# A change to a kernel

A Trainium2 kernel in raw Bass. Each change is traced through the code before it is run; then its result is given, and at the end why.

## The inputs

From the reference program:

~~~python
kernel_name = 'mk_gnn_resnorm_d1_gnn_r16_9d0d69'
_drawn_inputs = setup_inputs
def setup_inputs(seed: int=0):
    np.random.seed(seed)
    _w = jnp.asarray
    def _rec_inputs():
        import jax
        import jax.numpy as jnp
        _gk = jax.random.key(seed)
        x = -0.0003713 + 1 * jax.random.normal(jax.random.fold_in(_gk, 1), (6250, 256), jnp.float32)
        src = jax.random.randint(jax.random.fold_in(_gk, 2), (100000,), 0, 6250, jnp.int32)
        dst = jax.random.randint(jax.random.fold_in(_gk, 3), (100000,), 0, 6250, jnp.int32)
        _o = jnp.argsort(dst, stable=True)
        src = src[_o]
        dst = dst[_o]
        return (x, src, dst)
    x, src, dst = _rec_inputs()
    def _L0_gnn_setup():
        import jax, jax.numpy as jnp
        import numpy as np
        N_NODES = 3125
        def _gcn_layer(h_in, W, b, src, dst, norm_edge, n_nodes):
            h = h_in @ W
            msg = h[src] * norm_edge[:, None]
            agg = jax.ops.segment_sum(msg, dst, num_segments=n_nodes)
            return agg + b
        key = jax.random.key(seed)
        ks = jax.random.split(key, 8)
        n, c_in, c_out = (N_NODES, 256, 256)
        hid = 2 * c_out
        E = 50000
        x = jax.random.normal(ks[0], (n, c_in), dtype=jnp.float32)
        edge_index = jax.random.randint(ks[1], (2, E), 0, n, dtype=jnp.int64)
        def glorot(k, fan_in, fan_out):
            s = jnp.sqrt(6.0 / (fan_in + fan_out)).astype(jnp.float32)
            return jax.random.uniform(k, (fan_in, fan_out), jnp.float32, -s, s)
        return {'x': x, 'edge_index': edge_index, 'W1': glorot(ks[2], c_in, hid), 'b1': jnp.zeros((hid,), jnp.float32), 'W2': glorot(ks[3], hid, hid), 'b2': jnp.zeros((hid,), jnp.float32), 'W3': glorot(ks[4], hid, c_out), 'b3': jnp.zeros((c_out,), jnp.float32)}
    _L0_gnn_all = _L0_gnn_setup()
    _L0_gnn_in = {k: v for k, v in _L0_gnn_all.items() if k in ('W1', 'b1', 'W2', 'b2', 'W3', 'b3')}
    del _L0_gnn_all
    return {'x': x, 'src': src, 'dst': dst, 'L0_gnn_W1': _L0_gnn_in['W1'], 'L0_gnn_b1': _L0_gnn_in['b1'], 'L0_gnn_W2': _L0_gnn_in['W2'], 'L0_gnn_b2': _L0_gnn_in['b2'], 'L0_gnn_W3': _L0_gnn_in['W3'], 'L0_gnn_b3': _L0_gnn_in['b3']}
def setup_inputs(seed=0):
    import zlib
    import numpy as np
    out = dict(_drawn_inputs(seed))
    spreads = {'L0_gnn_b1': (0.0, 0.267), 'L0_gnn_b2': (0.0, 0.1), 'L0_gnn_b3': (0.0, 0.1)}
    factors = {'L0_gnn_W1': 8.0}
    for name, (base, spread) in spreads.items():
        noise = np.random.default_rng([zlib.crc32(name.encode()), seed]).standard_normal(out[name].shape)
        drawn = base * np.exp(spread * noise) if base else spread * noise
        out[name] = jnp.asarray(drawn.astype(out[name].dtype))
    for name, factor in factors.items():
        out[name] = (out[name] * factor).astype(out[name].dtype)
    return out
~~~

## The kernel

This version passes the check below. Parts that the changes do not touch are left out, as marked.

~~~python
from contextlib import ExitStack
import concourse.bass as bass
from concourse import mybir
from concourse.alu_op_type import AluOpType as ALU
F32 = mybir.dt.float32
BF16 = mybir.dt.bfloat16
I32 = mybir.dt.int32
ACT = mybir.ActivationFunctionType
AX = mybir.AxisListType
P = 128
SLOTS = 18
FRONT = 9
GROUPS = [range(0, 1), range(1, 3), range(3, 6), range(6, 9), range(9, 12), range(12, 15), range(15, 18)]
SURE = 16
ORDER = [*range(0, SURE - 1), *range(SURE, SLOTS), SURE - 1]
HOT_DVE = 29
HOT_ACT = 4
HOT = HOT_DVE + HOT_ACT
LAST_PLACES = [(3, 5, 9), (3, 5, 5), (5, 9, 12)]
BIG = 1 << 20
LN_EPS = 1e-5
def gnn_program(nc, x, src, dst, W1, b1, W2, b2, W3, b3, out):
    N, C = x.shape
    E = src.shape[0]
    HID = W1.shape[1]
    T = -(-N // P)
    LAST = N - (T - 1) * P
    CH = -(-E // P)
    RA = -(-CH // P)
    COLS = RA * P
    WHOLE = E // P
    REST = E - WHOLE * P
    SWEEP = -(-CH // SLOTS)
    LATE = (T - 1) * P
    KC, KH = C // P, HID // P
    WIDTH = [C, HID, C]
    HSTEPS = -(-CH // (2 * HOT))
    XG = 7
    XSTEPS = T // XG
    X_BY = [(0, 1), (0, 2), (1, 1), (0, 3), (1, 2), (0, 4), (1, 3)]
# ... lines 41 to 43 left out
    ctx = ExitStack()
    with ctx:
        def sb(name, shape, dt=F32):
            return ctx.enter_context(nc.sbuf_tensor(name, shape, dt))
        def sem(name):
            return ctx.enter_context(nc.semaphore(name))
        table = [nc.dram_tensor(f"table{i}", (T * P, w), F32).ap() for i, w in enumerate(WIDTH)]
        raw_src = sb("raw_src", [P, RA, P], I32)
        raw_dst = sb("raw_dst", [P, RA, P], I32)
        raw_next = sb("raw_next", [P, RA, P], I32)
        srcT = sb("srcT", [P, COLS], I32)
        dstT = sb("dstT", [P, COLS], I32)
        lo = sb("lo", [P, COLS], BF16)
        hi = sb("hi", [P, COLS], BF16)
        rows = sb("rows", [P, SLOTS, HID])
        dst_f = rows[:, 0:2, :].rearrange("p a b -> p (a b)")[:, 0:COLS]
        src_f = rows[:, 2:4, :].rearrange("p a b -> p (a b)")[:, 0:COLS]
        lo_i = rows[:, 4:6, :].rearrange("p a b -> p (a b)")[:, 0:COLS].bitcast(I32)
        hi_i = rows[:, 6:8, :].rearrange("p a b -> p (a b)")[:, 0:COLS].bitcast(I32)
        steps = rows[:, 8:12, :].rearrange("p a b -> p (a b)")[:, 0:P * HOT_DVE // 2].bitcast(BF16).rearrange(
            "p (j c) -> p j c", j=P)
        viol = rows[:, 12:14, :].rearrange("p a b -> p (a b)")[:, 0:COLS]
        late_hot = rows[:, 0:3, :].rearrange("p a b -> p (a b)")[:, 0:P * SLOTS // 2].bitcast(BF16).rearrange(
            "p (k j) -> p k j", j=P)
        first_hot = rows[:, 3:6, :].rearrange("p a b -> p (a b)")[:, 0:P * SLOTS // 2].bitcast(BF16).rearrange(
            "p (k j) -> p k j", j=P)
        before = rows[:, 14, 0:(T + 1) * RA].rearrange("p (t a) -> p t a", a=RA)
        few = sb("few", [P, P], I32)
        ids = sb("ids", [P, T * P], I32)
        row_i = sb("row_i", [P, 1], I32)
        row_f = sb("row_f", [P, 1])
        ident = sb("ident", [P, P])
        ones = sb("ones", [P, P])
        zeros = sb("zeros", [P, P], BF16)
        steps_f = sb("steps_f", [P, P], BF16)
        hot_v = [sb(f"hot_v{i}", [P, P + T, HOT_DVE], BF16) for i in range(2)]
        hot_a = [sb(f"hot_a{i}", [P, HOT_ACT, P + T], BF16) for i in range(2)]
        away = sb("away", [P, 2, HOT_ACT, P + T], BF16)
        deg = sb("deg", [P, T])
        root = sb("root", [P, T])
        dinv = sb("dinv", [P, T])
        ends = sb("ends", [P, RA])
        firsts = sb("firsts", [P, T + 1])
        counts = sb("counts", [P, T + 2])
        ctl = sb("ctl", [1, T + 2])
# ... lines 89 to 95 left out
        keep = sb("keep", [P, SLOTS], I32)
        above = sb("above", [P, 2, SLOTS], I32)
        early_src = sb("early_src", [P, SLOTS], I32)
        early_dst = sb("early_dst", [P, SLOTS], I32)
        late = sb("late", [P, P])
# ... lines 101 to 106 left out
        eps = sb("eps", [P, 1])
        xs = sb("xs", [P, T, C])
        idx = sb("idx", [P, SLOTS], I32)
        sel = sb("sel", [P, SLOTS, P])
        acc = sb("acc", [P, HID])
        agg = sb("agg", [P, HID])
        aggT = sb("aggT", [P, HID])
# ... lines 114 to 123 left out
        ps_acc = ctx.enter_context(nc.psum_tensor("ps_acc", [P, HID], F32))
        ps_T = ctx.enter_context(nc.psum_tensor("ps_T", [P, HID], F32))
        ps_h = ctx.enter_context(nc.psum_tensor("ps_h", [P, 512], F32))
        ps_o = ctx.enter_context(nc.psum_tensor("ps_o", [P, HID], F32))
        ps_e = [ctx.enter_context(nc.psum_tensor(f"ps_e{i}", [P, 512], F32)) for i in range(2)]
        ps_d = ctx.enter_context(nc.psum_tensor("ps_d", [P, 512], F32))
        assert KH == 4
        hidden_banks = [b[:, 0:P] for b in (ps_h, ps_d, ps_e[0], ps_e[1])]
        cleared = sem("cleared")
        dst_in = sem("dst_in")
        next_in = sem("next_in")
        src_in = sem("src_in")
        dst_float = sem("dst_float")
        src_float = sem("src_float")
        src_turned = sem("src_turned")
        src_kept = sem("src_kept")
# ... lines 140 to 146 left out
        iota_done = sem("iota_done")
        ident_done = sem("ident_done")
        dve = sem("dve")
        edge_turned = sem("edge_turned")
        edge_kept = sem("edge_kept")
        hot_made_v = sem("hot_made_v")
        hot_made_a = sem("hot_made_a")
        hot_used = sem("hot_used")
# ... lines 155 to 157 left out
        root_done = sem("root_done")
        control_done = sem("control_done")
        dinv_done = sem("dinv_done")
        late_made = sem("late_made")
        late_summed = sem("late_summed")
        x_scaled = [sem("x_scaled_v"), sem("x_scaled_a")]
        table0_out = sem("table0_out")
# ... lines 165 to 167 left out
        front_idx = sem("front_idx")
        back_idx = sem("back_idx")
        front_ready = sem("front_ready")
        back_ready = sem("back_ready")
        landed = [sem(f"landed{g}") for g in range(len(GROUPS))]
        opened = sem("opened")
        front_used = sem("front_used")
        window_done = sem("window_done")
        sum_taken = sem("sum_taken")
# ... lines 177 to 195 left out
        def nth(phase, t):
            return phase * T + t
        def nth_window(phase, t, per, w):
            return (phase * T + t) * per + w
        @block.sync
        def _(sp):
# ... lines 202 to 222 left out
                sp.dma_start(xs[:, lo_t:lo_t + n, :],
                             x[lo_t * P:(lo_t + n) * P, :].rearrange("(t p) c -> p t c", p=P)).then_inc(x_in, 16)
            sp.dma_start(xs[0:LAST, T - 1, :], x[(T - 1) * P:N, :]).then_inc(x_in, 16)
            for g in range(XSTEPS):
                by, nth_of = X_BY[g]
                sp.wait_ge(x_scaled[by], nth_of)
                sp.dma_start(table[0][g * XG * P:(g + 1) * XG * P, :].rearrange("(t p) c -> p t c", p=P),
# ... lines 230 to 280 left out
        def _(pool):
            nc.gpsimd.iota(few[:, :], pattern=[[1, P]], base=0, channel_multiplier=0).then_inc(iota_done, 1)
            nc.gpsimd.iota(row_i[:, :], pattern=[[0, 1]], base=0, channel_multiplier=1).then_inc(iota_done, 1)
            nc.gpsimd.iota(ids[:, :], pattern=[[1, T * P]], base=0, channel_multiplier=0).then_inc(iota_done, 1)
            def gather(phase, k, nodes=T * P):
                g = next(i for i, s in enumerate(GROUPS) if k in s)
                pool.indirect_dma_start(
                    out=rows[:, k, 0:WIDTH[phase]], out_offset=None, in_=table[phase][0:nodes, :],
                    in_offset=bass.IndirectOffsetOnAxis(ap=idx[:, k:k + 1], axis=0)).then_inc(landed[g], 16)
            def gather_if(need, phase, k, at_least):
                g = next(i for i, s in enumerate(GROUPS) if k in s)
# ... lines 292 to 295 left out
            def window(phase, v, need, nodes=T * P):
                pool.wait_ge(front_idx, v + 1)
                pool.sem_inc(pool_step, 1)
                if need is None:
                    gather(phase, 0, nodes)
                else:
                    gather_if(need, phase, 0, SLOTS)
                for k in range(1, FRONT):
                    gather(phase, k, nodes)
                pool.wait_ge(back_idx, v + 1)
                pool.sem_inc(pool_step, 1)
                for k in range(FRONT, SLOTS):
                    if need is None or k < SURE:
                        gather(phase, k, nodes)
                    else:
                        gather_if(need, phase, k, k)
            def one_window():
                for phase in range(3):
                    if phase == 0:
                        pool.wait_ge(table0_out, 16 * XSTEPS)
                        pool.sem_inc(pool_step, 1)
                        window(phase, 0, None)
                    else:
                        pool.wait_ge(stored, 16 * (T * phase - 1))
                        pool.sem_inc(pool_step, 1)
                        window(phase, nth(phase, 0), None, LATE)
                        pool.wait_ge(stored, 16 * T * phase)
                        pool.sem_inc(pool_step, 1)
                    with pool.Fori(1, T) as t:
                        need = pool.value_load(need_i[0:1, bass.ds(t, 1)], min_val=0, max_val=99)
                        window(phase, nth(phase, t), need)
            def sweeps():
                for phase in range(3):
                    if phase == 0:
                        pool.wait_ge(table0_out, 16 * XSTEPS)
                    else:
                        pool.wait_ge(stored, 16 * T * phase)
                    pool.sem_inc(pool_step, 1)
                    with pool.Fori(0, T) as t:
                        with pool.Fori(0, SWEEP) as w:
                            window(phase, nth_window(phase, t, SWEEP, w), None)
            pool.wait_ge(control_done, 1)
            general = pool.value_load(general_i[0:1, 0:1], min_val=0, max_val=1)
            with pool.If(general == 0):
# ... lines 340 to 343 left out
        def _(v_):
            v = nc.vector
            done = [0]
            def step(ins):
                done[0] += 1
                ins.then_inc(dve, 1)
                v_.wait_ge(dve, done[0])
# ... lines 351 to 360 left out
            step(v.tensor_copy(steps_f[:, :], few[:, :]))
            v.tensor_copy(steps[:, :, :], steps_f[:, :].unsqueeze(2).broadcast_to([P, P, HOT_DVE])).then_inc(steps_done, 1)
            v_.wait_ge(dst_in, 16 * 3)
            v.tensor_copy(dst_f, raw_dst[:, :, :].rearrange("p a b -> p (a b)")).then_inc(dst_float, 1)
            for a in range(RA):
                v_.wait_ge(edge_turned, a + 1)
                v.tensor_copy(dstT[:, a * P:(a + 1) * P], ps_e[a % 2][:, 0:P]).then_inc(edge_kept, 1)
            v_.wait_ge(edge_kept, RA)
            v.tensor_scalar(lo_i, dstT[:, :], P - 1, None, ALU.bitwise_and).then_inc(split_i, 1)
            step(v.tensor_scalar(hi_i, dstT[:, :], P.bit_length() - 1, None, ALU.arith_shift_right))
            v.tensor_copy(hi[:, :], hi_i).then_inc(split_done, 1)
            v_.wait_ge(split_done, 2)
            v_.wait_ge(steps_done, 1)
            with v_.Fori(0, HSTEPS) as i:
                for b in range(2):
                    v_.wait_ge(hot_used, 2 * i + b + 1)
                    c0 = (2 * i + b) * HOT
                    v.tensor_tensor(hot_v[b][:, 0:P, :], steps[:, :, :],
# ... lines 379 to 384 left out
            v_.wait_ge(root_done, 1)
            v.reciprocal(dinv[:, :], root[:, :]).then_inc(dinv_done, 1)
            v_.wait_ge(dinv_done, 1)
            v_.wait_ge(x_in, 16 * (XSTEPS + 1))
            for g in range(XSTEPS):
                if X_BY[g][0] == 0:
                    t0 = g * XG
                    v.tensor_tensor(xs[:, t0:t0 + XG, :], xs[:, t0:t0 + XG, :],
                                    dinv[:, t0:t0 + XG].unsqueeze(2).broadcast_to([P, XG, C]),
                                    ALU.mult).then_inc(x_scaled[0], 1)
            v_.wait_ge(next_in, 16 * 3)
            v.tensor_scalar(firsts[:, :], few[:, 0:T + 1], float(P), None, ALU.mult)
            step(v.tensor_copy(ends[:, :], raw_next[:, :, P - 2]))
            step(v.tensor_tensor(before, ends[:, :].unsqueeze(1).broadcast_to([P, T + 1, RA]),
                                 firsts[:, :].unsqueeze(2).broadcast_to([P, T + 1, RA]), ALU.is_lt))
            step(v.tensor_reduce(counts[:, 0:T + 1], before, AX.X, ALU.add))
            step(v.tensor_tensor(viol, raw_dst[:, :, :].rearrange("p a b -> p (a b)"),
                                 raw_next[:, :, :].rearrange("p a b -> p (a b)"), ALU.is_gt))
            v.tensor_reduce(counts[:, T + 1:T + 2], viol, AX.X, ALU.add).then_inc(counts_in, 1)
            v_.wait_ge(counts_done, 1)
            step(v.tensor_copy(ctl[:, :], ps_T[0:1, 0:T + 2]))
# ... lines 406 to 415 left out
            v.tensor_copy(slot0_i[:, 1:T + 1], moved[:, :])
            v.memset(slot0_i[:, 0:1], 0).then_inc(control_done, 1)
            v_.wait_ge(control_done, 1)
            v_.wait_ge(iota_done, 3)
            v_.wait_ge(src_kept, RA)
            v.tensor_tensor(late_hot, ids[:, LATE:LATE + P].unsqueeze(1).broadcast_to([P, SLOTS, P]),
                            srcT[:, 0:SLOTS].unsqueeze(2).broadcast_to([P, SLOTS, P]), ALU.is_equal)
            v.tensor_tensor(first_hot, few[:, :].unsqueeze(1).broadcast_to([P, SLOTS, P]),
                            dstT[:, 0:SLOTS].unsqueeze(2).broadcast_to([P, SLOTS, P]), ALU.is_equal).then_inc(late_made, 1)
            v.tensor_scalar(keep[:, :], srcT[:, 0:SLOTS], LATE, None, ALU.is_lt)
            step(v.tensor_scalar(above[:, 0, :], dstT[:, 0:SLOTS], 1, None, ALU.add))
            v.tensor_tensor(early_src[:, :], srcT[:, 0:SLOTS], keep[:, :], ALU.mult)
            step(v.tensor_tensor(above[:, 1, :], above[:, 0, :], keep[:, :], ALU.mult))
            step(v.tensor_scalar(early_dst[:, :], above[:, 1, :], 1, None, ALU.subtract))
            v_.wait_ge(late_summed, 1)
            v.tensor_copy(late[:, :], ps_d[:, 0:P])
            def prepare(n, t, base, part):
                if part == 0:
                    v_.wait_ge(front_used, n + 1)
                else:
                    v_.wait_ge(opened, n + 1)
                k = part * FRONT
                v.tensor_copy(idx[:, k:k + FRONT], srcT[:, bass.ds(base + k, FRONT)]).then_inc((front_idx, back_idx)[part], 1)
                v.tensor_tensor(sel[:, k:k + FRONT, :],
                                ids[:, bass.ds(t * P, P)].unsqueeze(1).broadcast_to([P, FRONT, P]),
                                dstT[:, bass.ds(base + k, FRONT)].unsqueeze(2).broadcast_to([P, FRONT, P]),
                                ALU.is_equal).then_inc((front_ready, back_ready)[part], 1)
            def prepare_early(n, part):
                if part == 0:
                    v_.wait_ge(front_used, n + 1)
                else:
                    v_.wait_ge(window_done, n)
                k = part * FRONT
                v.tensor_copy(idx[:, k:k + FRONT], early_src[:, k:k + FRONT]).then_inc((front_idx, back_idx)[part], 1)
                v.tensor_tensor(sel[:, k:k + FRONT, :], few[:, :].unsqueeze(1).broadcast_to([P, FRONT, P]),
                                early_dst[:, k:k + FRONT].unsqueeze(2).broadcast_to([P, FRONT, P]),
                                ALU.is_equal).then_inc((front_ready, back_ready)[part], 1)
            def take_sum(phase, n, tile, first):
                v_.wait_ge(window_done, n + 1)
                if first:
                    v_.wait_ge(own_in, 16 * (tile + 1))
                w = WIDTH[phase]
                v.tensor_tensor(acc[:, 0:w], ps_acc[:, 0:w], acc[:, 0:w], ALU.add).then_inc(sum_taken, 1)
            def finish(t, taken):
                v_.wait_ge(sum_taken, taken)
                v.scalar_tensor_tensor(y1[:, :], acc[:, 0:C], dinv[:, bass.ds(t, 1)], b3b[:, :], ALU.mult, ALU.add).then_inc(acc_used, 1)
                v_.wait_ge(acc_used, nth(2, t) + 2)
                v_.wait_ge(res_in, 16 * (t + 1))
                v.scalar_tensor_tensor(y2[:, :], y1[:, :], 0.0, res[:, :], ALU.max, ALU.add).then_inc(y_step, 1)
                v_.wait_ge(y_step, 2 * t + 1)
                v.bn_stats(stats[:, :], y2[:, :]).then_inc(y_step, 1)
                v_.wait_ge(y_step, 2 * t + 2)
                v_.sem_inc(dve_step, 1)
                v.bn_aggr(mv[:, :], stats[:, :]).then_inc(var_ready, 1)
                v_.wait_ge(sd_ready, t + 1)
                v.reciprocal(rstd[:, :], sd[:, :]).then_inc(var_ready, 1)
                v_.wait_ge(var_ready, 2 * t + 2)
                v_.wait_ge(y3_free, t + 1)
                v.tensor_scalar(y3[:, :], y2[:, :], mv[:, 0:1], rstd[:, 0:1], ALU.subtract, ALU.mult).then_inc(y_ready, 1)
            def base_of(t):
                return v_.value_load(base_i[0:1, bass.ds(t, 1)], min_val=0, max_val=CH - 1)
            def one_window():
                prepare(0, 0, 0, 0)
                prepare(0, 0, 0, 1)
                for phase in range(3):
                    with v_.Fori(1, T) as t:
                        n = nth(phase, t)
                        base = base_of(t)
                        prepare(n, t, base, 0)
                        take_sum(phase, n - 1, n - 1, True)
                        prepare(n, t, base, 1)
                        if phase == 2:
                            finish(t - 1, n + 1)
                    n = nth(phase, T)
                    if phase < 2:
                        prepare_early(n, 0)
                    take_sum(phase, n - 1, n - 1, True)
                    if phase < 2:
                        prepare_early(n, 1)
                    if phase == 2:
                        finish(T - 1, n + 1)
            def sweeps():
                for phase in range(3):
                    with v_.Fori(0, T) as t:
                        tile = nth(phase, t)
                        def one(w, first):
                            n = nth_window(phase, t, SWEEP, w)
                            prepare(n, t, w * SLOTS, 0)
                            prepare(n, t, w * SLOTS, 1)
                            v_.wait_ge(sum_taken, n + 1)
                            take_sum(phase, n, tile, first)
                        one(0, True)
                        with v_.Fori(1, SWEEP) as w:
                            one(w, False)
                        if phase == 2:
                            finish(t, (tile + 1) * SWEEP + 1)
            general = v_.value_load(general_i[0:1, 0:1], min_val=0, max_val=1)
            with v_.If(general == 0):
                one_window()
# ... lines 515 to 517 left out
        def _(act):
            act.wait_ge(src_in, 16 * 3)
            nc.scalar.activation(src_f, raw_src[:, :, :].rearrange("p a b -> p (a b)"), ACT.Copy).then_inc(src_float, 1)
            act.wait_ge(split_i, 1)
            nc.scalar.activation(lo[:, :], lo_i, ACT.Copy).then_inc(split_done, 1)
            act.wait_ge(next_in, 16 * 3)
            act.dma_start(w1[:, :, :], W1.rearrange("(k p) n -> p k n", p=P)).then_inc(weights_in, 16)
            act.dma_start(w2[:, :, :], W2.rearrange("(k p) n -> p k n", p=P)).then_inc(weights_in, 16)
            act.dma_start(w3[:, :, :], W3.rearrange("(k p) n -> p k n", p=P)).then_inc(weights_in, 16)
            act.dma_start(b3b[:, :], b3.rearrange("(a c) -> a c", a=1).broadcast_to([P, C])).then_inc(weights_in, 16)
            with nc.allow_non_contiguous_dma(reason="two bias vectors, one value to a partition"):
                act.dma_start(b1T[:, :], b1.rearrange("(m p) -> p m", p=P)).then_inc(weights_in, 16)
                act.dma_start(b2T[:, :], b2.rearrange("(m p) -> p m", p=P)).then_inc(weights_in, 16)
            act.wait_ge(split_done, 2)
            act.wait_ge(steps_done, 1)
            with act.Fori(0, HSTEPS) as i:
                for b in range(2):
                    act.wait_ge(hot_used, 2 * i + b + 1)
                    act.sem_inc(act_step, 1)
                    c0 = (2 * i + b) * HOT + HOT_DVE
# ... lines 538 to 546 left out
            nc.scalar.activation(root[:, :], deg[:, :], ACT.Sqrt).then_inc(root_done, 1)
            act.wait_ge(dinv_done, 1)
            act.wait_ge(x_in, 16 * (XSTEPS + 1))
            for g in range(XSTEPS):
                if X_BY[g][0] == 1:
                    for t in range(g * XG, (g + 1) * XG):
                        ins = nc.scalar.activation(xs[:, t, :], xs[:, t, :], ACT.Copy, scale=dinv[:, t:t + 1])
                    ins.then_inc(x_scaled[1], 1)
            for a in range(RA):
                act.wait_ge(src_turned, a + 1)
                nc.scalar.activation(srcT[:, a * P:(a + 1) * P], ps_e[a % 2][:, 0:P], ACT.Copy).then_inc(src_kept, 1)
            act.sem_inc(acc_used, 1)
            act.wait_ge(weights_in, 16 * 6)
            def scale(phase, t, per):
                n = nth(phase, t)
                w = WIDTH[phase]
                act.wait_ge(sum_taken, (n + 1) * per + 1)
                act.sem_inc(act_step, 1)
                nc.scalar.activation(agg[:, 0:w], acc[:, 0:w], ACT.Copy, scale=dinv[:, bass.ds(t, 1)]).then_inc(agg_ready, 1)
                act.wait_ge(agg_ready, n + 1)
                act.sem_inc(acc_used, 1)
            def relu_T(ps, bias, m):
                nc.scalar.activation(hT[:, m * P:(m + 1) * P], ps, ACT.Relu,
                                     bias=bias[:, m:m + 1]).then_inc(hT_ready, 1)
# ... lines 571 to 604 left out
        def _(pe):
            mm = nc.tensor.matmul
            pe.sem_inc(hot_used, 2)
            pe.sem_inc(front_used, 1)
            pe.sem_inc(sum_taken, 1)
            pe.wait_ge(ident_done, 1)
            def turn_edges(of, floated, turned_, kept):
                pe.wait_ge(floated, 1)
                for a in range(RA):
                    if a >= 2:
                        pe.wait_ge(kept, a - 1)
                    nc.tensor.transpose(ps_e[a % 2][:, 0:P], of[:, a * P:(a + 1) * P], ident[:, :]).then_inc(turned_, 1)
            turn_edges(dst_f, dst_float, edge_turned, edge_kept)
            pe.wait_ge(ones_done, 1)
            mm(ps_d[:, 0:T], zeros[:, :], zeros[:, 0:T], start=True, stop=False, skip_group_check=True)
            with pe.Fori(0, HSTEPS) as i:
                for b in range(2):
                    n = 2 * i + b + 1
                    def add(place, tile):
                        return mm(ps_d[:, 0:T], place, tile, start=False, stop=False, skip_group_check=True)
                    pe.wait_ge(hot_made_v, n)
# ... lines 626 to 628 left out
                    for c in range(HOT_ACT):
                        last = add(hot_a[b][:, c, 0:P], hot_a[b][:, c, P:P + T])
                    last.then_inc(hot_used, 1)
            mm(ps_d[:, 0:T], zeros[:, :], zeros[:, 0:T], start=False, stop=True, skip_group_check=True).then_inc(deg_done, 1)
            pe.wait_ge(edge_kept, RA)
            turn_edges(src_f, src_float, src_turned, src_kept)
            pe.wait_ge(counts_in, 1)
            mm(ps_T[:, 0:T + 2], ones[:, :], counts[:, :], start=True, stop=True).then_inc(counts_done, 1)
            pe.wait_ge(late_made, 1)
            for k in range(SLOTS):
                ins = mm(ps_d[:, 0:P], late_hot[:, k, :], first_hot[:, k, :], start=(k == 0), stop=(k == SLOTS - 1))
            ins.then_inc(late_summed, 1)
            pe.wait_ge(control_done, 1)
            pe.wait_ge(weights_in, 16 * 6)
            def slots(phase, n, ks, first, need=None):
                w = WIDTH[phase]
                for k in ks:
                    for g, s in enumerate(GROUPS):
                        if k == next(o for o in ORDER if o in s):
                            pe.wait_ge(landed[g], 16 * len(s) * (n + 1))
                    if k == 0:
                        pe.wait_ge(front_ready, n + 1)
                        pe.wait_ge(sum_taken, n + 1)
                    if k == FRONT:
                        pe.wait_ge(back_ready, n + 1)
                    if need is not None and k >= SURE:
                        with pe.If(need >= k):
                            mm(ps_acc[:, 0:w], sel[:, k, :], rows[:, k, 0:w], start=False, stop=False)
                        continue
                    ins = mm(ps_acc[:, 0:w], sel[:, k, :], first if k == 0 else rows[:, k, 0:w],
                             start=(k == 0), stop=(k == ORDER[-1]))
                    if k == 0:
                        ins.then_inc(opened, 1)
                    if k == FRONT - 1:
                        ins.then_inc(front_used, 1)
                    if k == ORDER[-1]:
                        ins.then_inc(window_done, 1)
# ... lines 666 to 686 left out
            def one_window():
                for phase in range(3):
                    def first_rows(t):
                        at = pe.value_load(slot0_i[0:1, bass.ds(t, 1)], min_val=0, max_val=SLOTS - 1)
                        return rows[:, bass.ds(at, 1), 0:WIDTH[phase]].rearrange("p a w -> p (a w)")
                    def steady(t, places):
                        n = nth(phase, t)
                        need = pe.value_load(need_i[0:1, bass.ds(t, 1)], min_val=0, max_val=99)
                        at_turn, at_hidden, at_product = places
                        slots(phase, n, ORDER[0:at_turn], first_rows(t))
                        if phase < 2:
                            turn(phase, t - 1)
                        slots(phase, n, ORDER[at_turn:at_hidden], None, need)
                        if phase == 0:
                            hidden(t - 1)
                        slots(phase, n, ORDER[at_hidden:at_product], None, need)
                        if phase < 2:
                            product(phase, t - 1)
                        slots(phase, n, ORDER[at_product:], None, need)
                    n = nth(phase, 0)
                    slots(phase, n, ORDER[:-1], rows[:, 0, 0:WIDTH[phase]])
                    if phase > 0:
                        pe.wait_ge(made_ready, n)
                        mm(ps_acc[:, 0:WIDTH[phase]], late[:, :], made[:, 0:WIDTH[phase]], start=False, stop=False)
                    slots(phase, n, ORDER[-1:], None)
                    with pe.Fori(1, T - 1) as t:
                        steady(t, (5, 9, SLOTS if phase == 1 else 12))
                    steady(T - 1, LAST_PLACES[phase])
                    if phase < 2:
                        turn(phase, T - 1)
                        if phase == 0:
                            hidden(T - 1)
                        product(phase, T - 1)
# ... lines 720 to 734 left out
_INS = ['x', 'src', 'dst', 'L0_gnn_W1', 'L0_gnn_b1', 'L0_gnn_W2', 'L0_gnn_b2', 'L0_gnn_W3', 'L0_gnn_b3']
def kernel(**inputs):
# ... lines 737 to 742 left out
    for name in _INS:
        a = _np.ascontiguousarray(inputs[name])
        arrays[f"in_{name}_dram"] = a
        args.append(nc.dram_tensor(f"in_{name}_dram", a.shape, _mybir.dt.from_np(a.dtype), kind="ExternalInput").ap())
    out = nc.dram_tensor("out_0_dram", inputs["x"].shape, _mybir.dt.float32, kind="ExternalOutput").ap()
# ... lines 748 to 751 left out
~~~

## The check

Each version is built for the chip and then run in the instruction-level simulator with its race detector on. The run must end, and the outputs must be finite and agree with the reference within bounds. A version can fail by a data race, a semaphore race, a deadlock, NaN or inf, wrong values, a read of memory that it has not written, or a refusal by the build. The simulator fills memory that was never written with NaN and refuses most reads of bytes that still belong to an earlier tile. The race detector takes semaphore waits and drains, with what follows from them, as order. Queue order serves between TensorE's matmuls and transposes, except in the row-tile case below; on another engine it does not order a compute instruction's write after an earlier compute instruction's read, whatever the distance. It also counts as data races, when nothing orders them, two engines on one PSUM bank and 32-partition quadrant, reads included; two matmuls from different row tiles of one tiling mode into one bank and quadrant; and two Pool instructions in which different Q7 cores both read or both write the same 16 partitions, the cores being counted from each operand's start partition. A wait on an engine's compute instruction covers its earlier compute instructions. Most reads of SBUF or PSUM bytes last written under another tensor's name are refused, padding included.

## Change 1, to the kernel above

~~~diff
--- before.py
+++ after.py
@@ -48,6 +48,7 @@
         def sem(name):
             return ctx.enter_context(nc.semaphore(name))
         table = [nc.dram_tensor(f"table{i}", (T * P, w), F32).ap() for i, w in enumerate(WIDTH)]
+        places = nc.dram_tensor("places", (SLOTS, P), I32).ap()
         raw_src = sb("raw_src", [P, RA, P], I32)
         raw_dst = sb("raw_dst", [P, RA, P], I32)
         raw_next = sb("raw_next", [P, RA, P], I32)
@@ -56,18 +57,25 @@
         lo = sb("lo", [P, COLS], BF16)
         hi = sb("hi", [P, COLS], BF16)
         rows = sb("rows", [P, SLOTS, HID])
-        dst_f = rows[:, 0:2, :].rearrange("p a b -> p (a b)")[:, 0:COLS]
-        src_f = rows[:, 2:4, :].rearrange("p a b -> p (a b)")[:, 0:COLS]
-        lo_i = rows[:, 4:6, :].rearrange("p a b -> p (a b)")[:, 0:COLS].bitcast(I32)
-        hi_i = rows[:, 6:8, :].rearrange("p a b -> p (a b)")[:, 0:COLS].bitcast(I32)
-        steps = rows[:, 8:12, :].rearrange("p a b -> p (a b)")[:, 0:P * HOT_DVE // 2].bitcast(BF16).rearrange(
+        src_f = sb("src_f", [P, COLS])[:, :]
+        sel = sb("sel", [P, SLOTS, P])
+        src_wide = rows[:, :, C:C + P].bitcast(I32)
+        is_here = rows[:, :, C + P:C + 2 * P]
+        steps = sel[:, :, :].rearrange("p a b -> p (a b)")[:, 0:P * HOT_DVE // 2].bitcast(BF16).rearrange(
             "p (j c) -> p j c", j=P)
-        viol = rows[:, 12:14, :].rearrange("p a b -> p (a b)")[:, 0:COLS]
-        late_hot = rows[:, 0:3, :].rearrange("p a b -> p (a b)")[:, 0:P * SLOTS // 2].bitcast(BF16).rearrange(
+        work = [sb(f"work{i}", [P, (P + T + 1) * HOT_DVE // 2]) for i in range(2)]
+        hot_v = [w[:, :].bitcast(BF16)[:, 0:(P + T) * HOT_DVE].rearrange("p (j c) -> p j c", c=HOT_DVE) for w in work]
+        dst_f = work[0][:, 0:COLS]
+        lo_i = work[0][:, COLS:2 * COLS].bitcast(I32)
+        hi_i = work[1][:, 0:COLS].bitcast(I32)
+        viol = work[0][:, 0:COLS]
+        before = work[0][:, COLS:COLS + (T + 1) * RA].rearrange("p (t a) -> p t a", a=RA)
+        in_tile = work[1][:, 0:SLOTS * T].rearrange("p (k t) -> p k t", t=T)
+        of_tile = work[1][:, SLOTS * T:2 * SLOTS * T].rearrange("p (k t) -> p k t", t=T)
+        late_hot = work[1][:, 0:P * SLOTS // 2].bitcast(BF16).rearrange(
             "p (k j) -> p k j", j=P)
-        first_hot = rows[:, 3:6, :].rearrange("p a b -> p (a b)")[:, 0:P * SLOTS // 2].bitcast(BF16).rearrange(
+        first_hot = work[0][:, 0:P * SLOTS // 2].bitcast(BF16).rearrange(
             "p (k j) -> p k j", j=P)
-        before = rows[:, 14, 0:(T + 1) * RA].rearrange("p (t a) -> p t a", a=RA)
         few = sb("few", [P, P], I32)
         ids = sb("ids", [P, T * P], I32)
         row_i = sb("row_i", [P, 1], I32)
@@ -76,12 +84,14 @@
         ones = sb("ones", [P, P])
         zeros = sb("zeros", [P, P], BF16)
         steps_f = sb("steps_f", [P, P], BF16)
-        hot_v = [sb(f"hot_v{i}", [P, P + T, HOT_DVE], BF16) for i in range(2)]
         hot_a = [sb(f"hot_a{i}", [P, HOT_ACT, P + T], BF16) for i in range(2)]
         away = sb("away", [P, 2, HOT_ACT, P + T], BF16)
         deg = sb("deg", [P, T])
         root = sb("root", [P, T])
         dinv = sb("dinv", [P, T])
+        place = sb("place", [SLOTS, P], I32)
+        tile_i = sb("tile_i", [P, SLOTS], I32)
+        src_dinv = sb("src_dinv", [P, SLOTS])
         ends = sb("ends", [P, RA])
         firsts = sb("firsts", [P, T + 1])
         counts = sb("counts", [P, T + 2])
@@ -107,7 +117,6 @@
         eps = sb("eps", [P, 1])
         xs = sb("xs", [P, T, C])
         idx = sb("idx", [P, SLOTS], I32)
-        sel = sb("sel", [P, SLOTS, P])
         acc = sb("acc", [P, HID])
         agg = sb("agg", [P, HID])
         aggT = sb("aggT", [P, HID])
@@ -127,6 +136,7 @@
         ps_o = ctx.enter_context(nc.psum_tensor("ps_o", [P, HID], F32))
         ps_e = [ctx.enter_context(nc.psum_tensor(f"ps_e{i}", [P, 512], F32)) for i in range(2)]
         ps_d = ctx.enter_context(nc.psum_tensor("ps_d", [P, 512], F32))
+        ps_l = ctx.enter_context(nc.psum_tensor("ps_l", [P, 512], F32))
         assert KH == 4
         hidden_banks = [b[:, 0:P] for b in (ps_h, ps_d, ps_e[0], ps_e[1])]
         cleared = sem("cleared")
@@ -158,6 +168,14 @@
         root_done = sem("root_done")
         control_done = sem("control_done")
         dinv_done = sem("dinv_done")
+        wide_in = sem("wide_in")
+        place_done = sem("place_done")
+        place_out = sem("place_out")
+        here_done = sem("here_done")
+        src_dinv_spread = sem("src_dinv_spread")
+        src_dinv_done = sem("src_dinv_done")
+        front_scaled = sem("front_scaled")
+        back_scaled = sem("back_scaled")
         late_made = sem("late_made")
         late_summed = sem("late_summed")
         x_scaled = [sem("x_scaled_v"), sem("x_scaled_a")]
@@ -223,6 +241,10 @@
                 sp.dma_start(xs[:, lo_t:lo_t + n, :],
                              x[lo_t * P:(lo_t + n) * P, :].rearrange("(t p) c -> p t c", p=P)).then_inc(x_in, 16)
             sp.dma_start(xs[0:LAST, T - 1, :], x[(T - 1) * P:N, :]).then_inc(x_in, 16)
+            sp.wait_ge(place_done, 1)
+            sp.dma_start(places[:, :], place[:, :]).then_inc(place_out, 16)
+            sp.wait_ge(place_out, 16)
+            sp.dma_start(src_wide, places.rearrange("(a k) p -> a k p", a=1).broadcast_to([P, SLOTS, P])).then_inc(wide_in, 16)
             for g in range(XSTEPS):
                 by, nth_of = X_BY[g]
                 sp.wait_ge(x_scaled[by], nth_of)
@@ -281,7 +303,16 @@
         def _(pool):
             nc.gpsimd.iota(few[:, :], pattern=[[1, P]], base=0, channel_multiplier=0).then_inc(iota_done, 1)
             nc.gpsimd.iota(row_i[:, :], pattern=[[0, 1]], base=0, channel_multiplier=1).then_inc(iota_done, 1)
+            pool.wait_ge(src_kept, 1)
+            for k in range(SLOTS):
+                g = next(i for i, s in enumerate(GROUPS) if k in s)
+                pool.indirect_dma_start(
+                    out=rows[:, k, 0:C], out_offset=None, in_=x[:, :],
+                    in_offset=bass.IndirectOffsetOnAxis(ap=srcT[:, k:k + 1], axis=0)).then_inc(landed[g], 16)
             nc.gpsimd.iota(ids[:, :], pattern=[[1, T * P]], base=0, channel_multiplier=0).then_inc(iota_done, 1)
+            pool.wait_ge(wide_in, 16)
+            pool.wait_ge(ident_done, 1)
+            nc.gpsimd.tensor_scalar(is_here, src_wide, row_f[:, 0:1], None, ALU.is_equal).then_inc(here_done, 1)
             def gather(phase, k, nodes=T * P):
                 g = next(i for i, s in enumerate(GROUPS) if k in s)
                 pool.indirect_dma_start(
@@ -314,7 +345,6 @@
                     if phase == 0:
                         pool.wait_ge(table0_out, 16 * XSTEPS)
                         pool.sem_inc(pool_step, 1)
-                        window(phase, 0, None)
                     else:
                         pool.wait_ge(stored, 16 * (T * phase - 1))
                         pool.sem_inc(pool_step, 1)
@@ -331,7 +361,10 @@
                     else:
                         pool.wait_ge(stored, 16 * T * phase)
                     pool.sem_inc(pool_step, 1)
-                    with pool.Fori(0, T) as t:
+                    if phase == 0:
+                        with pool.Fori(1, SWEEP) as w:
+                            window(phase, w, None)
+                    with pool.Fori(1 if phase == 0 else 0, T) as t:
                         with pool.Fori(0, SWEEP) as w:
                             window(phase, nth_window(phase, t, SWEEP, w), None)
             pool.wait_ge(control_done, 1)
@@ -369,6 +402,8 @@
             v.tensor_scalar(lo_i, dstT[:, :], P - 1, None, ALU.bitwise_and).then_inc(split_i, 1)
             step(v.tensor_scalar(hi_i, dstT[:, :], P.bit_length() - 1, None, ALU.arith_shift_right))
             v.tensor_copy(hi[:, :], hi_i).then_inc(split_done, 1)
+            v_.wait_ge(src_in, 16 * 3)
+            v.tensor_scalar(place[:, :], raw_src[0:SLOTS, 0, :], P - 1, None, ALU.bitwise_and).then_inc(place_done, 1)
             v_.wait_ge(split_done, 2)
             v_.wait_ge(steps_done, 1)
             with v_.Fori(0, HSTEPS) as i:
@@ -392,6 +427,39 @@
                     v.tensor_tensor(xs[:, t0:t0 + XG, :], xs[:, t0:t0 + XG, :],
                                     dinv[:, t0:t0 + XG].unsqueeze(2).broadcast_to([P, XG, C]),
                                     ALU.mult).then_inc(x_scaled[0], 1)
+            def prepare(n, t, base, part):
+                if part == 0:
+                    v_.wait_ge(front_used, n + 1)
+                else:
+                    v_.wait_ge(opened, n + 1)
+                k = part * FRONT
+                v.tensor_copy(idx[:, k:k + FRONT], srcT[:, bass.ds(base + k, FRONT)]).then_inc((front_idx, back_idx)[part], 1)
+                v.tensor_tensor(sel[:, k:k + FRONT, :],
+                                ids[:, bass.ds(t * P, P)].unsqueeze(1).broadcast_to([P, FRONT, P]),
+                                dstT[:, bass.ds(base + k, FRONT)].unsqueeze(2).broadcast_to([P, FRONT, P]),
+                                ALU.is_equal).then_inc((front_ready, back_ready)[part], 1)
+            v.tensor_scalar(tile_i[:, :], srcT[:, 0:SLOTS], P.bit_length() - 1, None, ALU.arith_shift_right)
+            step(v.memset(src_dinv[:, :], 0.0))
+            step(v.tensor_tensor(in_tile, few[:, 0:T].unsqueeze(1).broadcast_to([P, SLOTS, T]),
+                                 tile_i[:, :].unsqueeze(2).broadcast_to([P, SLOTS, T]), ALU.is_equal))
+            v_.wait_ge(src_dinv_spread, 1)
+            for part, ps in enumerate((ps_h, ps_o)):
+                ks = slice(part * FRONT, part * FRONT + FRONT)
+                ins = v.tensor_tensor(of_tile[:, ks, :], ps[:, 0:FRONT * T].rearrange("p (k t) -> p k t", t=T),
+                                      in_tile[:, ks, :], ALU.mult)
+            step(ins)
+            v.tensor_reduce(src_dinv[:, :], of_tile, AX.X, ALU.add).then_inc(src_dinv_done, 1)
+            v_.wait_ge(src_dinv_done, 1)
+            for g, group in enumerate(GROUPS):
+                if group[0] < FRONT:
+                    v_.wait_ge(landed[g], 16 * len(group))
+            v.tensor_tensor(rows[:, 0:FRONT, 0:C], rows[:, 0:FRONT, 0:C],
+                            src_dinv[:, 0:FRONT].unsqueeze(2).broadcast_to([P, FRONT, C]), ALU.mult).then_inc(front_scaled, 1)
+            v_.wait_ge(iota_done, 3)
+            v_.wait_ge(src_kept, RA)
+            v_.wait_ge(hot_used, 2 * HSTEPS + 2)
+            prepare(0, 0, 0, 0)
+            prepare(0, 0, 0, 1)
             v_.wait_ge(next_in, 16 * 3)
             v.tensor_scalar(firsts[:, :], few[:, 0:T + 1], float(P), None, ALU.mult)
             step(v.tensor_copy(ends[:, :], raw_next[:, :, P - 2]))
@@ -416,30 +484,18 @@
             v.tensor_copy(slot0_i[:, 1:T + 1], moved[:, :])
             v.memset(slot0_i[:, 0:1], 0).then_inc(control_done, 1)
             v_.wait_ge(control_done, 1)
-            v_.wait_ge(iota_done, 3)
-            v_.wait_ge(src_kept, RA)
-            v.tensor_tensor(late_hot, ids[:, LATE:LATE + P].unsqueeze(1).broadcast_to([P, SLOTS, P]),
-                            srcT[:, 0:SLOTS].unsqueeze(2).broadcast_to([P, SLOTS, P]), ALU.is_equal)
-            v.tensor_tensor(first_hot, few[:, :].unsqueeze(1).broadcast_to([P, SLOTS, P]),
-                            dstT[:, 0:SLOTS].unsqueeze(2).broadcast_to([P, SLOTS, P]), ALU.is_equal).then_inc(late_made, 1)
-            v.tensor_scalar(keep[:, :], srcT[:, 0:SLOTS], LATE, None, ALU.is_lt)
-            step(v.tensor_scalar(above[:, 0, :], dstT[:, 0:SLOTS], 1, None, ALU.add))
-            v.tensor_tensor(early_src[:, :], srcT[:, 0:SLOTS], keep[:, :], ALU.mult)
-            step(v.tensor_tensor(above[:, 1, :], above[:, 0, :], keep[:, :], ALU.mult))
-            step(v.tensor_scalar(early_dst[:, :], above[:, 1, :], 1, None, ALU.subtract))
-            v_.wait_ge(late_summed, 1)
-            v.tensor_copy(late[:, :], ps_d[:, 0:P])
-            def prepare(n, t, base, part):
-                if part == 0:
-                    v_.wait_ge(front_used, n + 1)
-                else:
-                    v_.wait_ge(opened, n + 1)
-                k = part * FRONT
-                v.tensor_copy(idx[:, k:k + FRONT], srcT[:, bass.ds(base + k, FRONT)]).then_inc((front_idx, back_idx)[part], 1)
-                v.tensor_tensor(sel[:, k:k + FRONT, :],
-                                ids[:, bass.ds(t * P, P)].unsqueeze(1).broadcast_to([P, FRONT, P]),
-                                dstT[:, bass.ds(base + k, FRONT)].unsqueeze(2).broadcast_to([P, FRONT, P]),
-                                ALU.is_equal).then_inc((front_ready, back_ready)[part], 1)
+            def early_and_late():
+                v.tensor_tensor(late_hot, ids[:, LATE:LATE + P].unsqueeze(1).broadcast_to([P, SLOTS, P]),
+                                srcT[:, 0:SLOTS].unsqueeze(2).broadcast_to([P, SLOTS, P]), ALU.is_equal)
+                v.tensor_tensor(first_hot, few[:, :].unsqueeze(1).broadcast_to([P, SLOTS, P]),
+                                dstT[:, 0:SLOTS].unsqueeze(2).broadcast_to([P, SLOTS, P]), ALU.is_equal).then_inc(late_made, 1)
+                v.tensor_scalar(keep[:, :], srcT[:, 0:SLOTS], LATE, None, ALU.is_lt)
+                step(v.tensor_scalar(above[:, 0, :], dstT[:, 0:SLOTS], 1, None, ALU.add))
+                v.tensor_tensor(early_src[:, :], srcT[:, 0:SLOTS], keep[:, :], ALU.mult)
+                step(v.tensor_tensor(above[:, 1, :], above[:, 0, :], keep[:, :], ALU.mult))
+                step(v.tensor_scalar(early_dst[:, :], above[:, 1, :], 1, None, ALU.subtract))
+                v_.wait_ge(late_summed, 1)
+                v.tensor_copy(late[:, :], ps_l[:, 0:P])
             def prepare_early(n, part):
                 if part == 0:
                     v_.wait_ge(front_used, n + 1)
@@ -475,17 +531,20 @@
             def base_of(t):
                 return v_.value_load(base_i[0:1, bass.ds(t, 1)], min_val=0, max_val=CH - 1)
             def one_window():
-                prepare(0, 0, 0, 0)
-                prepare(0, 0, 0, 1)
+                def steady(phase, t):
+                    n = nth(phase, t)
+                    base = base_of(t)
+                    prepare(n, t, base, 0)
+                    take_sum(phase, n - 1, n - 1, True)
+                    prepare(n, t, base, 1)
+                    if phase == 2:
+                        finish(t - 1, n + 1)
                 for phase in range(3):
-                    with v_.Fori(1, T) as t:
-                        n = nth(phase, t)
-                        base = base_of(t)
-                        prepare(n, t, base, 0)
-                        take_sum(phase, n - 1, n - 1, True)
-                        prepare(n, t, base, 1)
-                        if phase == 2:
-                            finish(t - 1, n + 1)
+                    if phase == 0:
+                        steady(phase, 1)
+                        early_and_late()
+                    with v_.Fori(2 if phase == 0 else 1, T) as t:
+                        steady(phase, t)
                     n = nth(phase, T)
                     if phase < 2:
                         prepare_early(n, 0)
@@ -495,20 +554,24 @@
                     if phase == 2:
                         finish(T - 1, n + 1)
             def sweeps():
-                for phase in range(3):
-                    with v_.Fori(0, T) as t:
-                        tile = nth(phase, t)
-                        def one(w, first):
-                            n = nth_window(phase, t, SWEEP, w)
+                def tile_sweep(phase, t, prepared=False):
+                    tile = nth(phase, t)
+                    def one(w, first, prepared=False):
+                        n = nth_window(phase, t, SWEEP, w)
+                        if not prepared:
                             prepare(n, t, w * SLOTS, 0)
                             prepare(n, t, w * SLOTS, 1)
-                            v_.wait_ge(sum_taken, n + 1)
-                            take_sum(phase, n, tile, first)
-                        one(0, True)
-                        with v_.Fori(1, SWEEP) as w:
-                            one(w, False)
-                        if phase == 2:
-                            finish(t, (tile + 1) * SWEEP + 1)
+                        v_.wait_ge(sum_taken, n + 1)
+                        take_sum(phase, n, tile, first)
+                    one(0, True, prepared)
+                    with v_.Fori(1, SWEEP) as w:
+                        one(w, False)
+                    if phase == 2:
+                        finish(t, (tile + 1) * SWEEP + 1)
+                tile_sweep(0, 0, True)
+                for phase in range(3):
+                    with v_.Fori(1 if phase == 0 else 0, T) as t:
+                        tile_sweep(phase, t)
             general = v_.value_load(general_i[0:1, 0:1], min_val=0, max_val=1)
             with v_.If(general == 0):
                 one_window()
@@ -528,6 +591,8 @@
             with nc.allow_non_contiguous_dma(reason="two bias vectors, one value to a partition"):
                 act.dma_start(b1T[:, :], b1.rearrange("(m p) -> p m", p=P)).then_inc(weights_in, 16)
                 act.dma_start(b2T[:, :], b2.rearrange("(m p) -> p m", p=P)).then_inc(weights_in, 16)
+            act.wait_ge(src_turned, 1)
+            nc.scalar.activation(srcT[:, 0:P], ps_e[0][:, 0:P], ACT.Copy).then_inc(src_kept, 1)
             act.wait_ge(split_done, 2)
             act.wait_ge(steps_done, 1)
             with act.Fori(0, HSTEPS) as i:
@@ -552,9 +617,16 @@
                     for t in range(g * XG, (g + 1) * XG):
                         ins = nc.scalar.activation(xs[:, t, :], xs[:, t, :], ACT.Copy, scale=dinv[:, t:t + 1])
                     ins.then_inc(x_scaled[1], 1)
-            for a in range(RA):
+            for a in range(1, RA):
                 act.wait_ge(src_turned, a + 1)
                 nc.scalar.activation(srcT[:, a * P:(a + 1) * P], ps_e[a % 2][:, 0:P], ACT.Copy).then_inc(src_kept, 1)
+            act.wait_ge(src_dinv_done, 1)
+            for k in range(FRONT, SLOTS):
+                for g, group in enumerate(GROUPS):
+                    if k == group[0]:
+                        act.wait_ge(landed[g], 16 * len(group))
+                ins = nc.scalar.activation(rows[:, k, 0:C], rows[:, k, 0:C], ACT.Copy, scale=src_dinv[:, k:k + 1])
+            ins.then_inc(back_scaled, 1)
             act.sem_inc(acc_used, 1)
             act.wait_ge(weights_in, 16 * 6)
             def scale(phase, t, per):
@@ -608,13 +680,15 @@
             pe.sem_inc(front_used, 1)
             pe.sem_inc(sum_taken, 1)
             pe.wait_ge(ident_done, 1)
-            def turn_edges(of, floated, turned_, kept):
+            def turn_edges(of, floated, turned_, kept, blocks):
                 pe.wait_ge(floated, 1)
-                for a in range(RA):
+                for a in blocks:
                     if a >= 2:
                         pe.wait_ge(kept, a - 1)
                     nc.tensor.transpose(ps_e[a % 2][:, 0:P], of[:, a * P:(a + 1) * P], ident[:, :]).then_inc(turned_, 1)
-            turn_edges(dst_f, dst_float, edge_turned, edge_kept)
+            turn_edges(dst_f, dst_float, edge_turned, edge_kept, range(RA))
+            pe.wait_ge(edge_kept, RA)
+            turn_edges(src_f, src_float, src_turned, src_kept, range(1))
             pe.wait_ge(ones_done, 1)
             mm(ps_d[:, 0:T], zeros[:, :], zeros[:, 0:T], start=True, stop=False, skip_group_check=True)
             with pe.Fori(0, HSTEPS) as i:
@@ -630,14 +704,17 @@
                         last = add(hot_a[b][:, c, 0:P], hot_a[b][:, c, P:P + T])
                     last.then_inc(hot_used, 1)
             mm(ps_d[:, 0:T], zeros[:, :], zeros[:, 0:T], start=False, stop=True, skip_group_check=True).then_inc(deg_done, 1)
-            pe.wait_ge(edge_kept, RA)
-            turn_edges(src_f, src_float, src_turned, src_kept)
+            turn_edges(src_f, src_float, src_turned, src_kept, range(1, RA))
+            pe.wait_ge(here_done, 1)
+            pe.wait_ge(dinv_done, 1)
+            for k in range(SLOTS):
+                ins = mm((ps_h, ps_o)[k // FRONT][:, k % FRONT * T:(k % FRONT + 1) * T], is_here[:, k, :], dinv[:, :],
+                         start=True, stop=True)
+            ins.then_inc(src_dinv_spread, 1)
             pe.wait_ge(counts_in, 1)
             mm(ps_T[:, 0:T + 2], ones[:, :], counts[:, :], start=True, stop=True).then_inc(counts_done, 1)
-            pe.wait_ge(late_made, 1)
-            for k in range(SLOTS):
-                ins = mm(ps_d[:, 0:P], late_hot[:, k, :], first_hot[:, k, :], start=(k == 0), stop=(k == SLOTS - 1))
-            ins.then_inc(late_summed, 1)
+            pe.wait_ge(front_scaled, 1)
+            pe.wait_ge(back_scaled, 1)
             pe.wait_ge(control_done, 1)
             pe.wait_ge(weights_in, 16 * 6)
             def slots(phase, n, ks, first, need=None):
@@ -709,7 +786,13 @@
                         pe.wait_ge(made_ready, n)
                         mm(ps_acc[:, 0:WIDTH[phase]], late[:, :], made[:, 0:WIDTH[phase]], start=False, stop=False)
                     slots(phase, n, ORDER[-1:], None)
-                    with pe.Fori(1, T - 1) as t:
+                    if phase == 0:
+                        steady(1, (5, 9, 12))
+                        pe.wait_ge(late_made, 1)
+                        for k in range(SLOTS):
+                            ins = mm(ps_l[:, 0:P], late_hot[:, k, :], first_hot[:, k, :], start=(k == 0), stop=(k == SLOTS - 1))
+                        ins.then_inc(late_summed, 1)
+                    with pe.Fori(2 if phase == 0 else 1, T - 1) as t:
                         steady(t, (5, 9, SLOTS if phase == 1 else 12))
                     steady(T - 1, LAST_PLACES[phase])
                     if phase < 2:
~~~

### Trace

1. The hunks in order.
 - DRAM `places` is added. `src_f` becomes its own tensor. `sel` moves up and `steps` becomes a view of it.
 - `work[0..1]` holds `hot_v`, `dst_f`, `lo_i`, `hi_i`, `viol`, `before`, `in_tile`, `of_tile`, `late_hot`, `first_hot`. `rows` holds `src_wide` and `is_here`.
 - New `place`, `tile_i`, `src_dinv`, PSUM `ps_l`, eight semaphores.
 - SP stores `place` and loads it broadcast into `src_wide`.
 - Pool gathers window 0 from `x` early, moves the `ids` iota after it, makes `is_here`, and drops phase 0's window 0.
 - DVE makes `place`, then `src_dinv`, scales the front rows, and calls `prepare(0, 0, 0, 0)` and `prepare(0, 0, 0, 1)` before the counts. The late block becomes `early_and_late()`, after tile 1.
 - ACT keeps `srcT` block 0 before the degree loop and scales the back rows.
 - PE turns `src` block 0 early, spreads `dinv` into `ps_h`/`ps_o`, and moves the late sum into `ps_l`.

2. Sizes: N=6250, T=49, CH=782, RA=7, COLS=896, HSTEPS=12, SWEEP=44. `work` has 178*29/2 = 2581 floats. `hot_v` needs 177*29 = 5133 bf16, within 5162. `lo_i` ends at 1792, `before` at 896+350 = 1246, `of_tile` at 2*18*49 = 1764, the one-hots at 1152. `steps` takes 1856 of `sel`'s 2304. All fit. The SBUF total cannot be formed, because several tensors are in left-out lines. The seven printed PSUM tensors plus `ps_l` make eight banks.

3. Do the overlays in `work` collide? `dst_f` is read by the PE transposes; DVE takes `edge_turned` up to 7 before `lo_i` and `hot_v`. `lo_i` and `hi_i` are consumed before `v_.wait_ge(split_done, 2)`. `in_tile` comes after `dinv_done`, which rests on `root_done`. The producer of `deg` is left out (379-384), but a valid `deg` needs the finished degree sum. Closed as far as the lines show.

4. Is `sel` still being read as `steps` when `prepare` writes it? `v_.wait_ge(hot_used, 2 * HSTEPS + 2)` asks for 26. PE gives 2 at the start and two for each of 12 trips, so 26 means every hot tile was used, hence made. Closed.

5. Is `srcT[:, 0:SLOTS]` ordered for `tile_i`? ACT writes block 0 before its Sqrt, and DVE has waited for `root_done`, which that Sqrt increments. The wait covers ACT's earlier copy. Pool waits for `src_kept` at 1. PE's block 2 waits for `src_kept` at 1 before it reuses `ps_e[0]`. Closed.

6. Is the value of `src_dinv` right? `place[k, p]` is the edge's source modulo 128, `is_here[p, k, j]` is 1 where partition p is that remainder, and the product gives `dinv[remainder, t]` for 49 columns. Nine slots take 441 columns of a 512-column bank. Each matmul has start set and nothing accumulates, so clearing the bank's bits harms no earlier columns. `in_tile` selects the tile. Correct.

7. Are the rows scaled after landing? Front groups 0 to 3 are awaited by DVE, groups 4 to 6 by ACT, each at the full count for its one round. PE waits for `front_scaled` and `back_scaled`. The columns of gathers, `src_wide` and `is_here` (0-255, 256-383, 384-511) are disjoint. Closed.

8. Can Pool stall on the moved `ids` iota? Its gathers wait for `src_kept`, hence for PE, hence for `ident_done`. The making of `ident` lies in left-out lines 351-360; printed code waits for `iota_done` at 3 only later, before `ids` is read. Nothing printed shows a cycle there.

9. Can the moved `prepare` calls finish? Part 0 with n=0: `v_.wait_ge(front_used, n + 1)` asks for 1, and PE gave that with `pe.sem_inc(front_used, 1)`. It passes and raises `front_idx` and `front_ready` to 1. Part 1 with n=0: `v_.wait_ge(opened, n + 1)` asks for `opened` at 1.

10. Who raises `opened`? PE's preamble raises `hot_used` by 2, `front_used` by 1 and `sum_taken` by 1, and not `opened`. The printed increment is in `slots`: `if k == 0: ins.then_inc(opened, 1)`. The first one comes from window 0's slot-0 matmul.

11. What must PE pass before that matmul? After the spread it meets, in order: `pe.wait_ge(counts_in, 1)`, the `ps_T` matmul, `pe.wait_ge(front_scaled, 1)`, `pe.wait_ge(back_scaled, 1)`, `pe.wait_ge(control_done, 1)`, `pe.wait_ge(weights_in, 16 * 6)`, and only then `slots`. `counts_in` is raised by DVE's `v.tensor_reduce(counts[:, T + 1:T + 2], viol, AX.X, ALU.add).then_inc(counts_in, 1)`. That instruction now stands after `prepare(0, 0, 0, 1)` on DVE. `control_done` stands after it too.

12. So DVE holds at `opened` 0 < 1, and PE holds at `counts_in` 0 < 1. DVE's queue is strict FIFO as the Trainium skill's tensor engine page states, and the wait sits in its own instruction stream, so the reduce cannot pass it. In the earlier version both `prepare` calls were in `one_window`, after `counts_in` and `control_done` had been raised, so PE could open window 0 while DVE waited. The move removed that.

13. Could a left-out line raise `opened` beforehand? With a credit of 1, the wait for `n + 1` in `prepare(n, ..., 1)` would be met once window n-1 had opened, while that window's back slots still read `sel[:, 9:18, :]`, the very tile about to be overwritten. The wait guards only if its count is the number of windows opened. A credit would break the version that passes, so `opened` starts at 0.

14. Do the other engines break the cycle? Pool ends its preamble at `pool.wait_ge(control_done, 1)`, so it is stuck too. ACT can finish scaling the back rows, but `back_scaled` lies behind `counts_in` on PE and does not help. The later moves, such as `late_made` after tile 1 and `ps_l`, are never reached.

15. Weighing: the stop does not depend on data or timing, since `opened` needs PE past `counts_in` and `counts_in` needs DVE past `opened`. No earlier certain fault appears in the work overlays, the gathers, the spread or the scaling. The space sum stays unformed and is the only thing that could come first. The forecast is a deadlock at `prepare(0, 0, 0, 1)`.

Verdict before the run: it deadlocks (chance of passing: 3 in 100).

### Result

The version deadlocked.

~~~text
DeadlockException: Deadlock detected!
simulate(): machine quiescent with 21 timeline(s) still parked — deadlock:
  core 0 I-1297: parked on SemWait { wait: SyncWait { sync_type: semaphore, id: 156, ant_name: Some("opened"), wait_mode: sem_ge_imm, wait_value: Some(1), wait_reg: None }, receive_overhead_ns: 7 }
  core 0 I-2070: parked on SemWait { wait: SyncWait { sync_type: semaphore, id: 127, ant_name: Some("control_done"), wait_mode: sem_ge_imm, wait_value: Some(1), wait_reg: None }, receive_overhead_ns: 4 }
  core 0 I-2395: parked on SemWait { wait: SyncWait { sync_type: semaphore, id: 125, ant_name: Some("counts_in"), wait_mode: sem_ge_imm, wait_value: Some(1), wait_reg: None }, receive_overhead_ns: 29 }
[cut]
~~~

## Trying a fix

Steps 9 to 12 found it: I-1297 parks on `opened` at 1, I-2395 on `counts_in`, I-2070 on `control_done`; the message is cut. Window 0's back half has no earlier window to await, so its preparation needs exemption, while later windows keep the wait.

~~~diff
--- before.py
+++ after.py
@@ -428,8 +428,8 @@
                                     dinv[:, t0:t0 + XG].unsqueeze(2).broadcast_to([P, XG, C]),
                                     ALU.mult).then_inc(x_scaled[0], 1)
-            def prepare(n, t, base, part):
+            def prepare(n, t, base, part, fresh=False):
                 if part == 0:
                     v_.wait_ge(front_used, n + 1)
-                else:
+                elif not fresh:
                     v_.wait_ge(opened, n + 1)
                 k = part * FRONT
@@ -460,5 +460,5 @@
             v_.wait_ge(hot_used, 2 * HSTEPS + 2)
             prepare(0, 0, 0, 0)
-            prepare(0, 0, 0, 1)
+            prepare(0, 0, 0, 1, True)
             v_.wait_ge(next_in, 16 * 3)
             v.tensor_scalar(firsts[:, :], few[:, 0:T + 1], float(P), None, ALU.mult)
~~~

The vector engine now reaches `counts_in` without window 0. The back half of `sel` was last read as `steps`, which `hot_used` at 26 covers, and `idx` has no earlier reader. Window 1 still waits for `opened` at 2, so no count shifts. The risk is a fault the stop hid: the order of `late_made` after tile 1, the reused `work` tensors, or a left-out line. Traced through the printed lines, those hold, so a pass is likelier than not. Chance of passing: 77 in 100.

The patched version passed the check.

The run confirms that the printed deadlock is gone; on a chip the patched version was not run. The patch cures the fault: it drops a wait that had nothing to guard for window 0, and both early `prepare` calls stay where the change put them, so no part of the change is given up. The printed lines do not show that the `sweeps` branch ran.

## Why change 1 failed

The rule is that a wait moved earlier on one engine may not need an increment that another engine reaches only past something the first raises later. It follows from each engine running its own stream in order. Before the change, the calls stood after `counts_in` and `control_done` had been raised. A chip would hang as well, since the cycle is made of semaphore waits in the program (not run).

The trace in hindsight. The forecast was right, and steps 9 to 12 decided it. Step 13 is false in its argument, though not in its conclusion: before `prepare(n, ..., 1)` DVE has already run `take_sum` for window n-1, whose wait on `window_done` shows that the window has finished with `sel`. What the wait for `opened` at `n + 1` still guards in `one_window` is the row that slot 0 of window n takes from `first_rows`: Pool's back gathers wait for `back_idx` and could overwrite that row if it lies in the back half. The values of `slot0_i` come partly from left-out lines. Window 0 of phase 0 takes row 0, and its back gathers are issued early without a wait for `back_idx`; Pool's next wait for `back_idx` is at 2, for window 1. So it needs no such wait.

Steps 3 and 8 rested partly on left-out lines (the making of `deg` and of `ident`), so step 15 overstated when it called the space sum the only thing that could come first. The space sum left open in step 2 is settled: the version was built and simulated. The patched version shows no fault in the overlays, the gathers from `x`, the spread or the scaling under this check.

To carry over. When a call is moved earlier on one engine, list each wait inside it and check that the engine raising that semaphore can get there without an increment that now stands after the call.
